# A change to a kernel

A Trainium2 kernel in raw Bass. Each change is traced through the code before it is run; then its result is given, and at the end why.

## The inputs

The reference program's inputs, by name, type and shape:

~~~text
x: float32 [32, 64, 256]
ctx_2048: float32 [32, 64, 256]
L0_attn_w_q: float32 [256, 2048]
L0_attn_b_q: float32 [2048]
L0_attn_w_k: float32 [256, 2048]
L0_attn_b_k: float32 [2048]
L0_attn_w_v: float32 [256, 2048]
L0_attn_b_v: float32 [2048]
L0_attn_w_o: float32 [2048, 256]
L0_attn_b_o: float32 [256]
L0_xattn_w: float32 [256]
L0_xattn_u: float32 [256]
L0_ffn_gate_w: float32 [16, 256]
L0_ffn_expert_up_w: float32 [16, 352, 256]
L0_ffn_expert_down_w: float32 [16, 256, 176]
L0_ffn_shared_up_w: float32 [704, 256]
L0_ffn_shared_down_w: float32 [256, 352]
L1_attn_Wq: float32 [256, 256]
L1_attn_Wk: float32 [256, 256]
L1_attn_Wv: float32 [256, 256]
L1_attn_Wout: float32 [256, 256]
L1_attn_lambda_q1: float32 [8]
L1_attn_lambda_k1: float32 [8]
L1_attn_lambda_q2: float32 [8]
L1_attn_lambda_k2: float32 [8]
L1_attn_rms_weight: float32 [16]
L1_xattn_decay: float32 []
L1_xattn_W_in: float32 [256, 256]
L1_xattn_b_in: float32 [256]
L1_xattn_W_out: float32 [256, 256]
L1_xattn_b_out: float32 [256]
L1_xattn_gamma: float32 [256]
L1_xattn_beta: float32 [256]
L1_ffn_weight: float32 [256, 256]
L1_ffn_rram_variation: float32 [256, 256]
~~~

## The kernel

This version passes the check below. Parts that the changes do not touch are left out, as marked.

~~~python
import numpy as np
import concourse.bass as bass
from concourse import mybir
from contextlib import ExitStack
BATCH, SEQ, DIM = 32, 64, 256
P = 128
KC = DIM // P
TOK = 256
NBLK = BATCH * SEQ // TOK
TC = TOK // P
BB = TOK // SEQ
NEG = -1e38
H0, D0 = 16, 128
GH = 4
NGRP = H0 // GH
# ... lines 16 to 49 left out
def attention_and_wkv(nc, x, ctx_ch, w_qkv, w_o, b_qkv, b_o, wkv_wu, ident_h, mask_h, decay_h,
# ... lines 51 to 57 left out
    with ExitStack() as st:
# ... lines 59 to 65 left out
        w_hi = sb("w_hi", [P, NGRP, 3, KC, GW], f32r)
        w_lo = sb("w_lo", [P, NGRP, 3, KC, GW], f32r)
# ... lines 68 to 95 left out
        pt = sb("pt", [P, 2, TC * GH // 2, P])
        at_hi = sb("at_hi", [P, 2, GH // 2, TOK], f32r)
        at_lo = sb("at_lo", [P, 2, GH // 2, TOK], f32r)
        E2V, E2, EV, E, A, A2 = range(6)
        terms = sb("terms", [P, 6, NSEQ, SEQ1])
        kch = sb("kch", [P, NSEQ, SEQ1])
        decay = sb("decay", [P, NSEQ, SEQ1])
        top = sb("top", [P, NSEQ, SEQ1])
        vch = sb("vch", [P, NSEQ, SEQ])
        wu = sb("wu", [P, 2, KC])
        keep = sb("keep", [P, 2])
        time_w = sb("time_w", [P, SEQ])
        total_w = sb("total_w", [P, 1])
        csum = sb("csum", [P, NSEQ])
        PIECE, NSTG = KC * GW, 3
        stage = [terms[:, :, :, :].rearrange("p a b c -> p (a b c)")[:, n * PIECE:(n + 1) * PIECE]
                 for n in range(NSTG)]
        y_ch = terms[:, EV, :, :].rearrange("p g t -> p (g t)")[:, 0:NSEQ * SEQ]
        xk = xn
        p_proj = [pb(f"p_proj{n}", [P, 2 * TOK]) for n in range(2)]
        p_score = pb("p_score", [P, TC * GH, SEQ])
        p_pt = [pb(f"p_pt{n}", [P, TC * GH // 2, P]) for n in range(2)]
        p_pv = pb("p_pv", [P, GH // 2, TOK])
        p_out = pb("p_out", [P, TC, DIM])
        p_misc = pb("p_misc", [P, 2 * TOK])
        d_ident = sem("d_ident")
        d_const = sem("d_const")
        d_stage = [sem(f"d_stage{n}") for n in range(3)]
        d_x = sem("d_x")
        d_res = sem("d_res")
        d_ctx = sem("d_ctx")
        d_mid = sem("d_mid")
        s_set = sem("s_set")
        s_const16 = sem("s_const16")
        w_hi_done = sem("w_hi_done")
        w_lo_done = sem("w_lo_done")
        ln_var = sem("ln_var")
        ln_rstd = sem("ln_rstd")
        ln_done = sem("ln_done")
        ln_chain = sem("ln_chain")
        xt_done = sem("xt_done")
        xt_hi_done = sem("xt_hi_done")
        x_split = sem("x_split")
        qk_done = sem("qk_done")
        v_done = sem("v_done")
        qk_copied = sem("qk_copied")
        v_copied = sem("v_copied")
        scores_done = sem("scores_done")
        sm_chain = sem("sm_chain")
        shift_done = sem("shift_done")
        exp_done = sem("exp_done")
        inv_done = sem("inv_done")
        probs_ready = sem("probs_ready")
        t_done = sem("t_done")
        pt_copied = sem("pt_copied")
        pv_done = sem("pv_done")
        at_hi_done = sem("at_hi_done")
        at_split = sem("at_split")
        wo_done = sem("wo_done")
        res_ready = sem("res_ready")
        x1_ready = sem("x1_ready")
        kvar = sem("kvar")
        krs = sem("krs")
        k_norm = sem("k_norm")
        k_chain = sem("k_chain")
        kt_done = sem("kt_done")
        k_copied = sem("k_copied")
        wkv_chain = sem("wkv_chain")
        args_ready = sem("args_ready")
        wexp_done = sem("wexp_done")
        y_ready = sem("y_ready")
        keep_exp = sem("keep_exp")
        time_chain = sem("time_chain")
        c_weighed = sem("c_weighed")
        c_summed = sem("c_summed")
        d_csum = sem("d_csum")
        d_total = sem("d_total")
        c_chain = sem("c_chain")
        TIME_STEPS = 8
        HALVINGS = SEQ.bit_length() - 1
# ... lines 176 to 185 stand in the diff
                return qkv[:, g, o[0], :, :].rearrange("p a b -> p (a b)")
            return out[:, g * GH:g * GH + GH, :].rearrange("p a b -> p (a b)")
        block = st.enter_context(nc.Block())
        @block.sync
        def _(sp):
            def weights(n):
                wait(sp, w_lo_done, n - NSTG + 1)
                what, g, *o = PIECES[n]
                src = (w_qkv[:, g, o[0] * PIECE:(o[0] + 1) * PIECE] if what == "qkv"
                       else w_o[:, g * GH:g * GH + GH, :].rearrange("p h d -> p (h d)"))
                sp.dma_start(stage[n % NSTG], src).then_inc(d_stage[n % NSTG], 16)
            sp.dma_start(xin[:, :, :], x_blk[0]).then_inc(d_x, 16)
            sp.dma_start(ident[:, :], ident_h).then_inc(d_ident, 16)
            for n in range(NSTG):
                weights(n)
            sp.dma_start(b_col[:, :, :], b_qkv).then_inc(d_const, 16)
            sp.dma_start(mask16[:, :], mask_h).then_inc(d_const, 16)
            sp.dma_start(wu[:, :, :], wkv_wu).then_inc(d_const, 16)
            sp.dma_start(bo_row[:, :], b_o.partition_broadcast(P)).then_inc(d_const, 16)
            sp.dma_start(keep[:, 0:1], decay_h.partition_broadcast(P)).then_inc(d_const, 16)
            for n in range(NSTG, QKV_AT[2]):
                weights(n)
            def body(i, last):
                wait(sp, x1_ready, i)
                sp.dma_start(xres[:, :, :], x_blk[i]).then_inc(d_res, 16)
                if not last:
                    sp.wait_ge(ln_done, i + 1)
                    sp.dma_start(xin[:, :, :], x_blk[i + 1]).then_inc(d_x, 16)
            def wkv_load(i):
                wait(sp, y_ready, i)
                wait(sp, c_weighed, i)
                sp.dma_start(vch[:, :, :].rearrange("p (k b) t -> p k (b t)", k=KC),
                             ctx_blk[i]).then_inc(d_ctx, 16)
            def wkv_store(i):
                sp.wait_ge(x2_ready, i + 1)
                sp.dma_start(mid_blk[i], x1[:, :, :]).then_inc(d_mid, 16)
                sp.wait_ge(c_summed, i + 1)
                sp.dma_start(csum_blk[i], csum[:, :]).then_inc(d_csum, 16)
            body(0, False)
            for n in range(QKV_AT[2], len(PIECES)):
                weights(n)
            wkv_load(0)
            body(1, False)
            sp.wait_ge(time_chain, TIME_STEPS)
            sp.dma_start(ctx_total.rearrange("(a b) -> a b", a=1), total_w[0:1, :]).then_inc(d_total, 16)
            wkv_store(0)
            with sp.Fori(2, LAST) as i:
                wkv_load(i - 1)
                body(i, False)
                wkv_store(i - 1)
            wkv_load(LAST - 1)
            body(LAST, True)
            wkv_store(LAST - 1)
            wkv_load(LAST)
            wkv_store(LAST)
            sp.wait_ge(d_mid, 16 * NBLK)
            sp.wait_ge(d_csum, 16 * NBLK)
            sp.wait_ge(d_total, 16)
        @block.gpsimd
        def _(pool):
            pool.memset(probs[:, :, :], 0.0).then_inc(s_set, 1)
            pool.memset(half[:, :], -0.5).then_inc(s_set, 1)
            pool.wait_ge(s_set, 2)
            def norm_rstd(i):
                pool.wait_ge(ln_var, i + 1)
                pool.tensor_tensor(rstd[:, :], mv[:, :, 1], half[:, :], ALU.pow).then_inc(ln_rstd, 1)
            def k_rstd(i):
                pool.wait_ge(kvar, i + 1)
                pool.tensor_tensor(krstd[:, :], kmv[:, :, 1], half[:, :], ALU.pow).then_inc(krs, 1)
            def scale_probs(n):
                pool.wait_ge(inv_done, n + 1)
                wait(pool, t_done, 2 * n)
                for s in range(2):
                    r = slice(SEQ * s, SEQ * s + SEQ)
                    pool.tensor_tensor(
                        probs[r, :, SEQ * s:SEQ * s + SEQ], expd[r, :, :],
                        rowinv[r, :].unsqueeze(2).broadcast_to([SEQ, TC * GH, SEQ]), ALU.mult
                    ).then_inc(probs_ready, 1)
                    pool.wait_ge(probs_ready, 2 * n + s + 1)
            def residual(i):
# ... lines 266 to 284 left out
            def body(i, first, last):
                if not first:
# ... lines 287 to 290 left out
                for j in range(NGRP - 1 if last else NGRP):
                    scale_probs(NGRP * i + j + 1)
                    if j == 1 and not first:
# ... lines 294 to 305 left out
        def _(pe):
# ... lines 307 to 330 left out
            def project_v(n, g, c):
                pe.wait_ge(qk_copied, GH * n + 3 + c)
                for k in range(KC):
                    cols = slice(c * P, c * P + P)
                    mm = split3(p_proj[c][:, :], xt_hi[:, k, cols], xt_lo[:, k, cols],
                                w_hi[:, g, 2, k, :], w_lo[:, g, 2, k, :], k == 0, k == KC - 1)
                mm.then_inc(v_done, 1)
            def scores(n, par):
                pe.wait_ge(qk_copied, GH * (n + 1))
                wait(pe, shift_done, n)
                flat = p_score[:, :, :].rearrange("p a b -> p (a b)")
                nc.tensor.matmul(flat, ident16[:, :], mask16[:, :], start=True, stop=False,
                                 skip_group_check=True)
                for c in range(TC):
                    for hh in range(GH):
                        for s in range(2):
                            t0 = c * P + s * SEQ
                            mm = nc.tensor.matmul(
                                p_score[SEQ * s:SEQ * s + SEQ, c * GH + hh, :],
                                qk[:, par, hh, 0, t0:t0 + SEQ], qk[:, par, hh, 1, t0:t0 + SEQ],
                                start=False, stop=True, skip_group_check=True)
                mm.then_inc(scores_done, 1)
            def transpose_probs(n):
                pe.wait_ge(probs_ready, 2 * n + 2)
                wait(pe, pt_copied, 2 * n)
                for a in range(2):
                    for e in range(GH // 2):
                        for c in range(TC):
                            mm = nc.tensor.transpose(p_pt[a][:, e * TC + c, :],
                                                     probs[:, c * GH + a * 2 + e, :], ident[:, :])
                    mm.then_inc(t_done, 1)
            def mix_values(n, a, par):
                pe.wait_ge(pt_copied, 2 * n + a + 1)
                pe.wait_ge(v_copied, 2 * n + 2)
                wait(pe, at_split, 2 * n + a)
                for e in range(GH // 2):
                    for c in range(TC):
                        hh = a * 2 + e
                        mm = nc.tensor.matmul(p_pv[:, e, c * P:c * P + P],
                                              v[:, par, c, hh * D0:hh * D0 + D0],
                                              pt[:, a, e * TC + c, :], start=True, stop=True)
                mm.then_inc(pv_done, 1)
            def project_out(n, i, g, a):
                pe.wait_ge(at_split, 2 * n + a + 1)
                if g == 0 and a == 0:
                    wait(pe, x1_ready, i)
                for e in range(GH // 2):
                    h = g * GH + a * 2 + e
                    for c in range(TC):
                        cols = slice(c * P, c * P + P)
                        mm = split3(p_out[:, c, :], at_hi[:, a, e, cols], at_lo[:, a, e, cols],
                                    wo_hi[:, h, :], wo_lo[:, h, :],
                                    h == 0 and c == 0, h == H0 - 1)
                mm.then_inc(wo_done, 1)
            def ch_transpose(dst_sem, src):
                for c in range(TC):
                    for k in range(KC):
                        mm = nc.tensor.transpose(p_misc[:, k * TOK + c * P:k * TOK + c * P + P],
                                                 src[:, c, k * P:k * P + P], ident[:, :])
                mm.then_inc(dst_sem, 1)
            def k_transpose(i, x_done):
                pe.wait_ge(k_norm, i + 1)
                pe.wait_ge(x_split, x_done)
                wait(pe, x2_ready, i)
                ch_transpose(kt_done, xk)
            def y_transpose(i, x_done):
                pe.wait_ge(y_ready, i + 1)
                pe.wait_ge(x_split, x_done)
                for c in range(TC):
                    for k in range(KC):
                        mm = nc.tensor.matmul(p_misc[:, c * DIM + k * P:c * DIM + k * P + P],
                                              y_ch[:, k * TOK + c * P:k * TOK + c * P + P],
                                              ident[:, :], start=True, stop=True, is_transpose=True)
                mm.then_inc(yt_done, 1)
            def slot(i, j, first, last):
                m = NGRP * i + j
                nxt = (j + 2) % NGRP
                more = not (last and j >= 2)
                transpose_probs(m)
                if more:
# ... lines 411 to 417 stand in the diff
                    scores(m + 1, (j + 1) % 2)
                if j == 1 and not last:
                    x_transpose(i + 1)
                mix_values(m, 0, j % 2)
                if more:
                    project_qk(m + 2, nxt, 2)
                    project_qk(m + 2, nxt, 3)
                if j == 0 and not first:
                    k_transpose(i - 1, i + 1)
                if first:
                    pe.wait_ge(w_lo_done, OUT_AT[j])
# ... lines 429 to 434 stand in the diff
                    y_transpose(i - 1, i + 1 if last else i + 2)
                project_out(m, i, j, 1)
            def body(i, first, last):
                for j in range(NGRP):
                    slot(i, j, first, last)
            pe.wait_ge(d_ident, 16)
# ... lines 441 to 447 stand in the diff
                for c in range(TC):
                    project_v(g, g, c)
                if g == 0:
                    pe.wait_ge(s_const16, 1)
                    pe.wait_ge(d_const, 16 * 5)
                    scores(0, 0)
            body(0, True, False)
            body(1, False, False)
            with pe.Fori(2, LAST) as i:
                body(i, False, False)
            body(LAST, False, True)
            k_transpose(LAST, NBLK)
            y_transpose(LAST, NBLK)
        @block.scalar
        def _(act):
            def weights_hi(n):
                act.wait_ge(d_stage[n % NSTG], 16 * (n // NSTG + 1))
                nc.scalar.activation(piece(n, w_hi, wo_hi), stage[n % NSTG], ACT.Copy
                                     ).then_inc(w_hi_done, 1)
            def x_hi(i):
                act.wait_ge(xt_done, i + 1)
                wait(act, v_done, 2 * NGRP * i)
                nc.scalar.activation(xt_hi[:, :, :].rearrange("p a b -> p (a b)"), p_misc[:, :],
                                     ACT.Copy).then_inc(xt_hi_done, 1)
            def copy_qk(n, g, hh, par):
                act.wait_ge(qk_done, GH * n + hh + 1)
                if hh == 0:
                    wait(act, scores_done, n - 1)
                h = g * GH + hh
                for o in range(2):
                    ins = nc.scalar.activation(qk[:, par, hh, o, :],
                                               p_proj[hh % 2][:, o * TOK:o * TOK + TOK],
                                               ACT.Identity, bias=b_col[:, o, h:h + 1])
                ins.then_inc(qk_copied, 1)
            def exps(n):
                act.wait_ge(shift_done, n + 1)
                nc.scalar.activation(expd[:, :, :], shifted[:, :, :], ACT.Exp,
                                     scale=SCALE0).then_inc(exp_done, 1)
            def attn_hi(n, g, a):
                act.wait_ge(pv_done, 2 * n + a + 1)
                wait(act, wo_done, 2 * n + a - 1)
                for e in range(GH // 2):
                    h = g * GH + a * 2 + e
                    ins = nc.scalar.activation(at_hi[:, a, e, :], p_pv[:, e, :], ACT.Identity,
                                               bias=b_col[:, 2, h:h + 1])
                ins.then_inc(at_hi_done, 1)
            def wkv_k(i):
                act.wait_ge(kt_done, i + 1)
                wait(act, args_ready, i)
                nc.scalar.activation(kch[:, :, 1:SEQ1],
                                     p_misc[:, :].rearrange("p (g t) -> p g t", t=SEQ),
                                     ACT.Copy).then_inc(k_copied, 1)
            def wkv_exp(i):
                act.wait_ge(args_ready, i + 1)
                for a, b in ((E2, E2 + 1), (E, A2 + 1)):
                    args = terms[:, a:b, :, 1:SEQ1].rearrange("p a b t -> p (a b) t")
                    ins = nc.scalar.activation(args, args, ACT.Exp)
                ins.then_inc(wexp_done, 1)
            def body(i, first, last):
                for j in range(NGRP):
                    m = NGRP * i + j
                    nxt = (j + 2) % NGRP
                    more = not (last and j >= 2)
                    if more:
                        copy_qk(m + 2, nxt, 0, j % 2)
                        copy_qk(m + 2, nxt, 1, j % 2)
                    attn_hi(m, j, 0)
                    if more:
                        copy_qk(m + 2, nxt, 2, j % 2)
                    if not (last and j == NGRP - 1):
                        exps(m + 1)
                    if more:
                        copy_qk(m + 2, nxt, 3, j % 2)
# ... lines 521 to 527 stand in the diff
                        wkv_exp(i - 1)
                    if j == 1 and not last:
                        x_hi(i + 1)
            act.wait_ge(d_ident, 16)
            nc.scalar.activation(ident16[:, :], ident[:, :], ACT.Copy).then_inc(s_const16, 1)
            x_hi(0)
            for n in range(QKV_AT[0]):
                weights_hi(n)
            act.wait_ge(d_const, 16 * 5)
            nc.scalar.activation(keep[:, 1:2], keep[:, 0:1], ACT.Exp, scale=-1.0).then_inc(keep_exp, 1)
            for g in range(2):
                for hh in range(GH):
                    copy_qk(g, g, hh, g % 2)
                    if hh > 0:
# ... lines 542 to 548 stand in the diff
            with act.Fori(2, LAST) as i:
                body(i, False, False)
            body(LAST, False, True)
            wkv_k(LAST)
            wkv_exp(LAST)
        @block.vector
        def _(dve):
            LN_STEPS, K_STEPS, SM_STEPS, WKV_STEPS = 4, 4, 2, 15
            def stats(ch, src, dst_stat, dst_mv):
                ch.also(nc.vector.bn_stats(dst_stat[:, 0, :], src[:, 0, :]))
                ch(nc.vector.bn_stats(dst_stat[:, 1, :], src[:, 1, :]))
                nc.vector.nop(nofuse=True)
                ch.also(nc.vector.bn_aggr(dst_mv[:, 0, :], dst_stat[:, 0, :]))
                ch(nc.vector.bn_aggr(dst_mv[:, 1, :], dst_stat[:, 1, :]))
                ch.end()
            def norm_stats(i):
                dve.wait_ge(d_x, 16 * (i + 1))
                wait(dve, ln_done, i)
                ch = Chain(dve, ln_chain, i, LN_STEPS)
                stats(ch, xin, stat, mv)
                nc.vector.tensor_scalar(mv[:, :, 1], mv[:, :, 1], LN_EPS, None, ALU.add
                                        ).then_inc(ln_var, 1)
            def norm_apply(i, k_done):
                dve.wait_ge(ln_rstd, i + 1)
                wait(dve, kt_done, k_done)
                wait(dve, xt_done, i)
                for c in range(TC):
                    ins = nc.vector.tensor_scalar(xn[:, c, :], xin[:, c, :], mv[:, c, 0:1],
                                                  rstd[:, c:c + 1], ALU.subtract, ALU.mult)
                ins.then_inc(ln_done, 1)
            def weights_lo(n):
                dve.wait_ge(w_hi_done, n + 1)
                nc.vector.tensor_tensor(piece(n, w_lo, wo_lo), stage[n % NSTG],
                                        piece(n, w_hi, wo_hi).bitcast(f32), ALU.subtract
                                        ).then_inc(w_lo_done, 1)
            def x_lo(i):
                dve.wait_ge(xt_hi_done, i + 1)
                nc.vector.tensor_tensor(xt_lo[:, :, :].rearrange("p a b -> p (a b)"), p_misc[:, :],
                                        xt_hi[:, :, :].rearrange("p a b -> p (a b)").bitcast(f32),
                                        ALU.subtract).then_inc(x_split, 1)
            def copy_v(n, c, par):
                dve.wait_ge(v_done, 2 * n + c + 1)
                wait(dve, pv_done, 2 * (n - 1))
                nc.vector.tensor_copy(v[:, par, c, :], p_proj[c][:, :]).then_inc(v_copied, 1)
            def shift(n):
                dve.wait_ge(scores_done, n + 1)
                wait(dve, shift_done, n)
                ch = Chain(dve, sm_chain, n, SM_STEPS)
                ch(nc.vector.tensor_reduce(rowmax[:, :], p_score[:, :, :], AX.X, ALU.max))
                wait(dve, probs_ready, 2 * n)
                nc.vector.tensor_tensor(shifted[:, :, :], p_score[:, :, :],
                                        rowmax[:, :].unsqueeze(2).broadcast_to([P, TC * GH, SEQ]),
                                        ALU.subtract).then_inc(shift_done, 1)
            def sums(n):
                dve.wait_ge(exp_done, n + 1)
                wait(dve, inv_done, n)
                wait(dve, probs_ready, 2 * n)
                ch = Chain(dve, sm_chain, n, SM_STEPS)
                ch.n = 1
                ch(nc.vector.tensor_reduce(rowsum[:, :], expd[:, :, :], AX.X, ALU.add))
                nc.vector.reciprocal(rowinv[:, :], rowsum[:, :]).then_inc(inv_done, 1)
                ch.end()
            def copy_pt(n, a):
                dve.wait_ge(t_done, 2 * n + a + 1)
                wait(dve, pv_done, 2 * n + a - 1)
                nc.vector.tensor_copy(pt[:, a, :, :], p_pt[a][:, :, :]).then_inc(pt_copied, 1)
            def attn_lo(n, g, a):
                dve.wait_ge(at_hi_done, 2 * n + a + 1)
                for e in range(GH // 2):
                    h = g * GH + a * 2 + e
                    ins = nc.vector.scalar_tensor_tensor(
                        out=at_lo[:, a, e, :], in0=p_pv[:, e, :], scalar=b_col[:, 2, h:h + 1],
                        in1=at_hi[:, a, e, :].bitcast(f32), op0=ALU.add, op1=ALU.subtract)
                ins.then_inc(at_split, 1)
            def take_out(i):
                dve.wait_ge(wo_done, 2 * NGRP * (i + 1))
                dve.wait_ge(res_ready, i + 1)
                wait(dve, d_mid, 16 * i)
                nc.vector.tensor_tensor(x1[:, :, :], p_out[:, :, :], xres[:, :, :], ALU.add
                                        ).then_inc(x1_ready, 1)
# ... lines 629 to 669 left out
                ins.then_inc(args_ready, 1)
            def wkv_scan(i):
                dve.wait_ge(wexp_done, i + 1)
                dve.wait_ge(d_ctx, 16 * (i + 1))
                ch = Chain(dve, wkv_chain, i, WKV_STEPS)
                ch.n = 7
                ch.also(nc.vector.tensor_tensor(terms[:, EV, :, 1:SEQ1], terms[:, E, :, 1:SEQ1],
                                                vch[:, :, :], ALU.mult))
                ch(nc.vector.tensor_tensor(terms[:, E2V, :, 1:SEQ1], terms[:, E2, :, 1:SEQ1],
                                           vch[:, :, :], ALU.mult))
                ch.also(nc.vector.tensor_tensor_scan(flat(terms[:, E2V]), flat(terms[:, A2]),
                                                     flat(terms[:, E2V]), 0.0, ALU.mult, ALU.add))
                ch(nc.vector.tensor_tensor_scan(flat(terms[:, E2]), flat(terms[:, A2]),
                                                flat(terms[:, E2]), 0.0, ALU.mult, ALU.add))
            def wkv_mix(i):
                ch = Chain(dve, wkv_chain, i, WKV_STEPS)
                ch.n = 11
                ch(nc.vector.tensor_tensor(terms[:, A2, :, 1:SEQ1], terms[:, E2, :, 0:SEQ],
                                           terms[:, A, :, 1:SEQ1], ALU.mult))
                ch(nc.vector.tensor_tensor(terms[:, A, :, 1:SEQ1], terms[:, E2V, :, 0:SEQ],
                                           terms[:, A, :, 1:SEQ1], ALU.mult))
                ch(nc.vector.tensor_tensor(terms[:, A:, :, 1:SEQ1], terms[:, A:, :, 1:SEQ1],
                                           terms[:, EV:EV + 2, :, 1:SEQ1], ALU.add))
            def wkv_y(i):
                ch = Chain(dve, wkv_chain, i, WKV_STEPS)
                ch.n = 14
                ch(nc.vector.reciprocal(terms[:, A2, :, 1:SEQ1], terms[:, A2, :, 1:SEQ1]))
                nc.vector.tensor_tensor(y_ch.rearrange("p (g t) -> p g t", t=SEQ),
                                        terms[:, A, :, 1:SEQ1], terms[:, A2, :, 1:SEQ1],
                                        ALU.mult).then_inc(y_ready, 1)
                ch.end()
            def time_weights():
                ch = Chain(dve, time_chain, 0, TIME_STEPS)
                one, kk, g = (top[:, n, 0:SEQ] for n in range(3))
                ch(nc.vector.memset(one, 1.0))
                dve.wait_ge(keep_exp, 1)
                ch(nc.vector.tensor_scalar(keep[:, 1:2], keep[:, 1:2], 1.0, None, ALU.add))
                ch(nc.vector.reciprocal(keep[:, 1:2], keep[:, 1:2]))
                ch(nc.vector.tensor_scalar(kk, one, keep[:, 1:2], None, ALU.mult))
                ch(nc.vector.tensor_tensor_scan(g, kk, one, 0.0, ALU.mult, ALU.add))
                ch(nc.vector.tensor_scalar(g, g, 1.0 / SEQ, None, ALU.mult))
                ch(nc.vector.tensor_reduce(total_w[:, :], g, AX.X, ALU.add))
                ch(nc.vector.tensor_copy(time_w[:, :], top[:, 2, SEQ - 1::-1]))
                ch.end()
            def wkv_add(i):
                dve.wait_ge(yt_done, i + 1)
                nc.vector.tensor_tensor(x1[:, :, :], x1[:, :, :],
                                        p_misc[:, :].rearrange("p (c d) -> p c d", c=TC),
                                        ALU.add).then_inc(x2_ready, 1)
            def reset_columns():
                dve.wait_ge(w_lo_done, len(PIECES))
                nc.vector.memset(terms[:, :, :, :], 0.0).then_inc(s_set, 1)
                nc.vector.memset(kch[:, :, :], NEG).then_inc(s_set, 1)
                nc.vector.memset(decay[:, :, :], NEG).then_inc(s_set, 1)
                dve.wait_ge(s_set, 5)
                for k in range(KC):
                    nc.vector.tensor_scalar(per_seq(decay, k), terms[:, 0, 0:BB, 0:SEQ], wu[:, 0, k:k + 1],
                                            None, ALU.add).then_inc(s_set, 1)
                dve.wait_ge(s_set, 7)
            def body(i, first, last):
                for j in range(NGRP):
                    m = NGRP * i + j
                    more = not (last and j >= 2)
                    copy_pt(m, 0)
                    copy_pt(m, 1)
                    if j == 0:
                        if not first:
                            k_stats(i - 1)
                            k_apply(i - 1, i + 1)
                    if not (last and j == NGRP - 1):
                        shift(m + 1)
                    attn_lo(m, j, 0)
                    if j == 0 and not last:
                        norm_stats(i + 1)
                        norm_apply(i + 1, i)
                    if j == 1 and not first:
                        wkv_args(i - 1)
                    if not (last and j == NGRP - 1):
                        sums(m + 1)
                    if j == 3 and not first:
# ... lines 750 to 771 stand in the diff
            x_lo(0)
            for n in range(QKV_AT[0]):
                weights_lo(n)
            dve.wait_ge(d_const, 16 * 5)
            for g in range(2):
                weights_lo(QKV_AT[g])
                weights_lo(QKV_AT[g] + 1)
                for c in range(TC):
                    copy_v(g, c, g % 2)
                weights_lo(QKV_AT[g] + 2)
# ... lines 782 to 788 stand in the diff
            with dve.Fori(2, LAST) as i:
                body(i, False, False)
            body(LAST, False, True)
            k_stats(LAST)
            k_apply(LAST, NBLK)
            wkv_args(LAST)
            wkv_scan(LAST)
            wkv_mix(LAST)
            wkv_y(LAST)
            wkv_add(LAST)
def experts_and_layer1(nc, x_mid, ctx_sum, ctx_total, summary, w_in, b_in, w_out, b_out, w_up,
                       w_down, gate, sel_h, w_qk, w_v, w_wo, lambdas, rms_col, gamma, beta, w_ffn,
                       rope_h, bd_mask_h, circ_h, ident_h, mask_h, out):
    f32, f32r, bf16 = mybir.dt.float32, mybir.dt.float32r, mybir.dt.bfloat16
    ALU, ACT, AX = mybir.AluOpType, mybir.ActivationFunctionType, mybir.AxisListType
    mid_blk = x_mid.rearrange("(i c p) d -> i p c d", c=TC, p=P)
    out_blk = out.rearrange("(i c p) d -> i p c d", c=TC, p=P)
    sum_blk = summary.rearrange("(i c s) d -> i s c d", c=TC, s=2)
    with ExitStack() as st:
        def sb(name, shape, dt=f32):
            return st.enter_context(nc.sbuf_tensor("b_" + name, shape, dt))
        def pb(name, shape, dt=f32):
            return st.enter_context(nc.psum_tensor("b_" + name, shape, dt))
        def sem(name):
            return st.enter_context(nc.semaphore("b_" + name))
        up_hi = sb("up_hi", [P, FT, 2, KC, P], f32r)
        up_lo = sb("up_lo", [P, FT, 2, KC, P], f32r)
        down = sb("down", [P, FT, DIM])
        gate_w = sb("gate_w", [P, KC, NEXP])
        sel = sb("sel", [96, FT, P], bf16)
        qk_w = sb("qk_w", [P, 4, KC, DIM])
        v_w = sb("v_w", [P, KC, DIM])
        wo_w = sb("wo_w", [P, KC, DIM])
        ffn_w = sb("ffn_w", [P, 3, KC, DIM], bf16)
        ident = sb("ident", [P, P])
        ident16 = sb("ident16", [P, P], bf16)
        mask16 = sb("mask16", [P, USUB * SEQ], bf16)
        rope_t = sb("rope_t", [P, 2, SEQ])
        bd_mask = sb("bd_mask", [P, USUB])
        circ = sb("circ", [P, P])
        gamma_r = sb("gamma_r", [P, DIM])
        beta_r = sb("beta_r", [P, DIM])
        lam = sb("lam", [P, 4, D1])
        lam_s = sb("lam_s", [P, 4])
        neg_lam = sb("neg_lam", [P, 1])
        rms_c = sb("rms_c", [P, 1])
        half = sb("half", [P, 2 * H1])
        xin = sb("xin", [P, TC, DIM])
        xres = sb("xres", [P, TC, DIM])
        xnm = sb("xnm", [P, TC, DIM])
        xtn = sb("xtn", [P, KC, TOK])
        xt_hi = sb("xt_hi", [P, KC, TOK], f32r)
        xt_lo = sb("xt_lo", [P, KC, TOK], f32r)
        col_w = sb("col_w", [P, 2, TOK])
        act_w = sb("act_w", [P, 2, 2, TOK])
        lg_t = sb("lg_t", [NEXP, TOK])
        lg = sb("lg", [P, TC, NEXP])
        r2 = sb("r2", [P, 5, TC])
        gpad = sb("gpad", [P, TC, 16])
        grep = sb("grep", [P, TC, 16])
        gtop = sb("gtop", [P, TC, 8])
        gsel = sb("gsel", [P, TC, 8])
        gmask = sb("gmask", [P, TC, 4])
        epad = sb("epad", [P, TC, 24])
        erep = sb("erep", [P, TC, 24])
        etop = sb("etop", [P, TC, 8])
        esel = sb("esel", [P, TC, 8])
        cw = sb("cw", [P, TC, NEXP])
        cw16 = sb("cw16", [P, TC, 3, 32], bf16)
        cw_t = sb("cw_t", [96, TOK], bf16)
        nstat = sb("nstat", [P, 5, TC, 6])
        nmv = sb("nmv", [P, 5, TC, 2])
        nrs = sb("nrs", [P, 5, TC])
        x3 = sb("x3", [P, TC, DIM])
        x4 = sb("x4", [P, TC, DIM])[:, :, :]
        att = sb("att", [P, TC, DIM])
        xt1 = sb("xt1", [P, KC, TOK])
        bc = sb("bc", [P, TC, DIM])
        rope = sb("rope", [P, 2, TOK])
        q_bd = sb("q_bd", [P, 4, TC, P])
# ... lines 869 to 902 left out
        names = """d_early d_sel d_proj d_sum proj_done rows_t cols_ready rows_ready f_done f_read
            f_chain g_read c_read d_const d_w0 d_w1 d_x d_res d_bc d_out s_set set_chain const16
            w_hi_done w_lo_done pre_done pre_read g_done u_done c_done tanh_done t_done a_done
# ... lines 906 to 969 left out
        def _(sp):
            def weights(p):
                w = slice(2 * p, min(2 * p + 2, FT))
                n = (w.stop - w.start) * TW
                wait(sp, S["w_lo_done"], p - 1)
# ... lines 975 to 1124 left out
        def _(pe):
# ... lines 1126 to 1208 left out
            def moe_first(i, p):
                pe.wait_ge(S["w_lo_done"], p + 1)
# ... lines 1211 to 1213 left out
                if p in (3, 5):
                    n = (3, 5).index(p)
# ... lines 1216 to 1437 left out
        def _(dve):
# ... lines 1439 to 1677 left out
            def weights_lo(p):
                dve.wait_ge(S["w_hi_done"], p + 1)
                w = slice(2 * p, min(2 * p + 2, FT))
                nc.vector.tensor_tensor(up_lo[:, w].rearrange("p a b c d -> p (a b c d)"),
                                        stage[p % 2][:, 0:(w.stop - w.start) * TW],
                                        up_hi[:, w].rearrange("p a b c d -> p (a b c d)").bitcast(f32),
                                        ALU.subtract).then_inc(S["w_lo_done"], 1)
            def moe_first(i, p):
                moe(i, p)
                if p + 2 < NPAIR:
                    weights_lo(p + 2)
# ... lines 1689 to 1692 left out
                if p in (3, 5):
                    n = (3, 5).index(p)
# ... lines 1695 to 1703 left out
            for what, in PRE:
                if what in pres:
                    pres[what](0)
                if what in ("pre_soft", "pre_top"):
                    weights_lo(0 if what == "pre_soft" else 1)
# ... lines 1709 to 1720 left out
def lay_out(inputs):
# ... lines 1722 to 1728 left out
    w = w.reshape(3, KC, P, NGRP, GH * D0).transpose(2, 3, 0, 1, 4)
    put("w_qkv", w.reshape(P, NGRP, -1))
# ... lines 1731 to 1806 left out
~~~

## The check

Each version is built for the chip and then run in the instruction-level simulator with its race detector on. The run must end, and the outputs must be finite and agree with the reference within bounds. A version can fail by a data race, a semaphore race, a deadlock, NaN or inf, wrong values, a read of memory that it has not written, or a refusal by the build. The simulator fills memory that was never written with NaN and refuses most reads of bytes that still belong to an earlier tile.

## Change 1, to the kernel above

~~~diff
--- before.py
+++ after.py
@@ -176,10 +176,13 @@
         yt_done = sem("yt_done")
         x2_ready = sem("x2_ready")
         LAST = NBLK - 1
-        PIECES = [("qkv", g, o) for g in range(3) for o in range(3)] + [("out", 0)]
+        PIECES = [("qkv", g, o) for g in range(3) for o in range(3)]
+        PIECES.insert(-1, ("out", 0))
         PIECES += [("qkv", 3, o) for o in range(3)] + [("out", 1), ("out", 2), ("out", 3)]
         QKV_AT = [PIECES.index(("qkv", g, 2)) + 1 for g in range(NGRP)]
+        QK_AT = [PIECES.index(("qkv", g, 1)) + 1 for g in range(NGRP)]
         OUT_AT = [PIECES.index(("out", g)) + 1 for g in range(NGRP)]
+        SPLIT = [QKV_AT[2]] + OUT_AT[1:]
         def piece(n, qkv, out):
             what, g, *o = PIECES[n]
             if what == "qkv":
@@ -411,7 +414,7 @@
                     if nxt == 0:
                         pe.wait_ge(x_split, i + 2)
                     if first and j < 2:
-                        pe.wait_ge(w_lo_done, QKV_AT[nxt])
+                        pe.wait_ge(w_lo_done, QK_AT[nxt])
                     project_qk(m + 2, nxt, 0)
                     project_qk(m + 2, nxt, 1)
                 if not (last and j == NGRP - 1):
@@ -429,6 +432,8 @@
                 project_out(m, i, j, 0)
                 mix_values(m, 1, j % 2)
                 if more:
+                    if first and j < 2:
+                        pe.wait_ge(w_lo_done, QKV_AT[nxt])
                     project_v(m + 2, nxt, 0)
                     project_v(m + 2, nxt, 1)
                 if j == 3 and not first:
@@ -441,7 +446,7 @@
             x_transpose(0)
             pe.wait_ge(x_split, 1)
             for g in range(2):
-                pe.wait_ge(w_lo_done, QKV_AT[g] - 1)
+                pe.wait_ge(w_lo_done, QK_AT[g])
                 for hh in range(GH):
                     project_qk(g, g, hh)
                 pe.wait_ge(w_lo_done, QKV_AT[g])
@@ -521,7 +526,7 @@
                     if j == 0 and not first:
                         wkv_k(i - 1)
                     if first and j < NGRP - 1:
-                        for n in range(OUT_AT[j], OUT_AT[j + 1]):
+                        for n in range(SPLIT[j], SPLIT[j + 1]):
                             weights_hi(n)
                     attn_hi(m, j, 1)
                     if j == 1 and not first:
@@ -542,7 +547,7 @@
                         weights_hi(QKV_AT[g] + hh - 1)
                 if g == 0:
                     exps(0)
-            for n in range(QKV_AT[2], OUT_AT[0]):
+            for n in range(QKV_AT[1] + 3, QKV_AT[2]):
                 weights_hi(n)
             body(0, True, False)
             body(1, False, False)
@@ -750,22 +755,22 @@
                         wkv_y(i - 1)
                     if j == 2 and not first:
                         wkv_scan(i - 1)
-                    if first and j < NGRP - 1:
-                        for n in range(OUT_AT[j], OUT_AT[j + 1]):
-                            weights_lo(n)
-                    if first and j == NGRP - 1:
-                        reset_columns()
-                        time_weights()
                     attn_lo(m, j, 1)
                     if more:
                         copy_v(m + 2, 0, j % 2)
                         copy_v(m + 2, 1, j % 2)
+                    if first and j < NGRP - 1:
+                        for n in range(SPLIT[j], SPLIT[j + 1]):
+                            weights_lo(n)
                     if j == 2 and not first:
                         wkv_mix(i - 1)
                     if j == 1 and not last:
                         x_lo(i + 1)
                     if j == 3 and not first:
                         wkv_add(i - 1)
+                    if first and j == NGRP - 1:
+                        reset_columns()
+                        time_weights()
                 take_out(i)
             norm_stats(0)
             norm_apply(0, 0)
@@ -782,7 +787,7 @@
                 if g == 0:
                     shift(0)
                     sums(0)
-            for n in range(QKV_AT[2], OUT_AT[0]):
+            for n in range(QKV_AT[1] + 3, QKV_AT[2]):
                 weights_lo(n)
             body(0, True, False)
             body(1, False, False)
~~~

### Trace

1. The diff, hunk by hunk, no judgement.
 - Tables: `PIECES.insert(-1, ("out", 0))` reorders the weight pieces. `QK_AT` and `SPLIT` are new.
 - PE slot, first wait: `w_lo_done` threshold goes from `QKV_AT[nxt]` to `QK_AT[nxt]`.
 - PE slot, before `project_v`: a new wait on `QKV_AT[nxt]` for the first block, j < 2.
 - PE prologue: `QKV_AT[g] - 1` becomes `QK_AT[g]`.
 - ACT body: the `weights_hi` range becomes `SPLIT[j]..SPLIT[j+1]`, its place kept before `attn_hi(m, j, 1)`.
 - ACT prologue: the last range becomes `QKV_AT[1] + 3..QKV_AT[2]`.
 - DVE body: `weights_lo` moves behind `attn_lo(m, j, 1)` and both `copy_v`. `reset_columns` and `time_weights` move behind `wkv_add`.
 - DVE prologue: the same range as ACT. The weight waits and splits use the semaphores `w_hi_done`, `w_lo_done` and `d_stage`; their buffers are `stage` (an alias of `terms`), `w_hi`, `w_lo`, `wo_hi` and `wo_lo`.

2. Table values. The nine qkv pieces are indices 0 to 8, and `insert(-1, ...)` places the new element before the last one. The order is 0-2 for g0, 3-5 for g1, 6 = (qkv,2,0), 7 = (qkv,2,1), 8 = (out,0), 9 = (qkv,2,2), 10-12 for g3, 13 = out1, 14 = out2, 15 = out3. So `QKV_AT` = [3, 6, 10, 13], `QK_AT` = [2, 5, 8, 12], `OUT_AT` = [9, 14, 15, 16] and `SPLIT` = [10, 14, 15, 16]. The old tables were `QKV_AT` = [3, 6, 9, 13] and `OUT_AT` = [10, 14, 15, 16].

3. Is each piece split exactly once, in order? DVE prologue: 0-2, then for g=0 pieces 3, 4, 5, for g=1 pieces 6, 7, 8, then `range(9, 10)` gives 9. Body 0: j=0 gives 10-13, j=1 gives 14, j=2 gives 15. ACT: 0-2, then `QKV_AT[g] + hh - 1` gives 3, 4, 5 and 6, 7, 8, then 9, then the same body ranges. Both lists are 0 to 15 in sequence, so counts and pieces agree.

4. Are the PE thresholds sufficient? Slot 0 projects q,k of g2 after count 8, which covers 6 and 7. `OUT_AT[0]` = 9 covers piece 8, read by `project_out(0,0,0,0)`. The new wait of 10 covers piece 9, the v weights, before `project_v(2, 2, 0)`. Slot 1 asks for 12, covering 10 and 11, then 14 for out1, then 13 for v of g3, already met. Every read of weights lies behind its count.

5. Does the PE prologue change? `QK_AT[0]` = 2 and `QK_AT[1]` = 5 equal the old `QKV_AT[g] - 1`. Nothing changes there.

6. SP now sends pieces 3 to 9 before `body(0, False)`. Piece 9 carries `wait(sp, w_lo_done, n - NSTG + 1)` with 7. `weights_lo(6)` stands in the DVE prologue for g=1 and needs `weights_hi(6)`, which ACT issues after `copy_qk(1,1,1)`. That needs `project_qk(1, 1, 1)` behind count 5, and pieces 0 to 4 are split by the first half of the g=0 trip. `weights_lo(5)` needs `weights_hi(5)` at hh=3 of g=0, which depends on nothing from body 0. Piece 9 is sent, and SP then passes `ln_done` ≥ 1 and goes on to pieces 10 to 15.

7. Stage slots in body 0. The thresholds on SP are: n=10 waits 8, n=11 waits 9, n=12 waits 10, n=13 waits 11. The prologue on DVE ends with `w_lo_done` = 10. So 10, 11 and 12 can be loaded, filling all three slots, while 13 must wait until `weights_lo(10)` has finished reading `stage[1]`. The definition of `wait` is left out; its calls give a threshold that is passed only when not positive, and 11 is positive.

8. Where does each engine stand at j=0 of block 0? ACT order: `copy_qk(2,2,0)`, `copy_qk(2,2,1)`, `attn_hi(0,0,0)`, `copy_qk(2,2,2)`, `exps(1)`, `copy_qk(2,2,3)`, then `weights_hi` of 10, 11, 12, 13, then `attn_hi(0,0,1)`. `weights_hi(13)` waits `d_stage[1]` ≥ 16 * (13 // 3 + 1) = 80. Slot 1 takes pieces 1, 4, 7, 10 and 13, so 80 needs the fifth load, piece 13 itself.

9. DVE order at the same j: `copy_pt(0,0)`, `copy_pt(0,1)`, `shift(1)`, `attn_lo(0,0,0)`, `norm_stats(1)`, `norm_apply(1,0)`, `sums(1)`, `attn_lo(0,0,1)`, two `copy_v`, and only then `weights_lo(10)`. `attn_lo(0,0,1)` opens with `dve.wait_ge(at_hi_done, 2 * n + a + 1)`, that is 2. The first increment comes from `attn_hi(0,0,0)`, the second only from `attn_hi(0,0,1)`.

10. Do these waits close a ring? ACT is held at `weights_hi(13)` until piece 13 lands. SP is held before piece 13 until `w_lo_done` ≥ 11. The eleventh increment is `weights_lo(10)` on DVE, which stands behind `attn_lo(0,0,1)`. That waits for `at_hi_done` ≥ 2 from `attn_hi(0,0,1)`, which stands behind `weights_hi(13)` on ACT. The Trainium skill's tensor engine page says ACT and DVE are strict FIFO, so neither can pass the blocked instruction. No other code increments `w_lo_done`, `at_hi_done` or `d_stage[1]` in the printed lines. The ring is closed on every schedule.

11. Did the earlier placement avoid this? There `weights_lo` of 10 to 13 stood before `attn_lo(0,0,1)`, so DVE could retire 10 while ACT was still before `attn_hi(0,0,1)`. The move took away exactly that; four pieces against `NSTG` = 3 slots make it matter. At j=1 and j=2 there is a single piece (14, then 15), with thresholds 12 and 13 already met by the preceding trip, so those would not block.

12. `reset_columns` behind `copy_v` and `wkv_add`: block 0 has `first` true, so `wkv_add` is skipped, and `dve.wait_ge(w_lo_done, len(PIECES))` still guards the memset of `terms` against stage readers. No wkv step uses `terms` before block 1, so this move is harmless.

13. Could a race be met before the stop? PE reads of weights are behind their counts (step 4), and stage reuse is behind `w_lo_done` (step 7). Nothing found competes. The forecast is a stop in block 0, slot 0, with ACT at `weights_hi(13)`, SP before piece 13 and DVE at `attn_lo(0,0,1)`; PE then stalls too, on `at_split`.

Verdict before the run: it deadlocks (chance of passing: 2 in 100).

### Result

The version deadlocked.

~~~text
DeadlockException: Deadlock detected!
simulate(): machine quiescent with 34 timeline(s) still parked — deadlock:
  core 0 I-187: parked on SemWait { wait: SyncWait { sync_type: semaphore, id: 128, ant_name: Some("a_inv_done"), wait_mode: sem_ge_imm, wait_value: Some(3), wait_reg: None }, receive_overhead_ns: 8 }
  core 0 I-2850: parked on SemWait { wait: SyncWait { sync_type: semaphore, id: 103, ant_name: Some("a_d_stage1"), wait_mode: sem_ge_imm, wait_value: Some(80), wait_reg: None }, receive_overhead_ns: 8 }
  core 0 I-3393: parked on SemWait { wait: SyncWait { sync_type: semaphore, id: 133, ant_name: Some("a_at_hi_done"), wait_mode: sem_ge_imm, wait_value: Some(2), wait_reg: None }, receive_overhead_ns: 7 }
  core 0 I-705: parked on SemWait { wait: SyncWait { sync_type: semaphore, id: 134, ant_name: Some("a_at_split"), wait_mode: sem_ge_imm, wait_value: Some(2), wait_reg: None }, receive_overhead_ns: 29 }
[cut]
~~~

## Trying a fix

Step 10 found this ring: a_d_stage1 at 80 is ACT's wait for piece 13, a_at_hi_done at 2 is DVE's `attn_lo(0,0,1)`, and a_at_split at 2 is PE's. SP's line is cut. ACT must release `attn_hi(m, j, 1)` before the splits, matching DVE's new order.

~~~diff
--- before.py
+++ after.py
@@ -526,8 +526,8 @@
                     if j == 0 and not first:
                         wkv_k(i - 1)
+                    attn_hi(m, j, 1)
                     if first and j < NGRP - 1:
                         for n in range(SPLIT[j], SPLIT[j + 1]):
                             weights_hi(n)
-                    attn_hi(m, j, 1)
                     if j == 1 and not first:
                         wkv_exp(i - 1)
~~~

`attn_hi(0,0,1)` needs only counts reached in the prologue, so DVE reaches `weights_lo(10)` and SP can send piece 13. Slot 1 then finds 12, 13 and 14 supplied by j=0, and slots 2 and 3 find 15 and 16 supplied one trip earlier. `x_hi` still follows the splits and DVE matches it with `x_lo`. The piece order and every count stay; the left-out lines are the remaining risk. Chance of passing: 92 in 100.

The patched version passed the check.

The run confirms that the ring is gone; the patched version was not run on a chip. It cures the fault and keeps every move of the change. It gives up the early ACT splits: in block 0 they now start after `attn_hi(m, j, 1)`. The forecast's "needs only counts reached in the prologue" is false: `attn_hi(0,0,1)` waits for `pv_done` ≥ 2, which `mix_values(0, 1, 0)` supplies in slot 0.

## Why change 1 failed

The rule is that an in-order engine must not wait for a slot's refill ahead of the increment that another engine awaits before it frees that slot for the refill. It comes from the code's waits plus the skill page's strict FIFO for ACT and DVE; the same waits would hang a chip (not run). Before the change, `weights_lo` stood before `attn_lo(m, j, 1)`, so DVE freed the slot without needing `attn_hi(m, j, 1)`.

The trace in hindsight. The forecast of a deadlock was right. Step 10 decided it, on the counts of steps 7 to 9, and those hold. The tables of step 2, the piece order of step 3 and the thresholds of step 4 recount correctly. Step 7 rested on the left-out `wait` helper, read from its calls; the stop fits that reading. Step 13 named PE's stall; the message also shows a wait on `inv_done`, likely Pool's `scale_probs(2)`, a follower that the step did not name. The failing run does not test step 12 on `reset_columns`; the patched version keeps that move and passed.

To carry over. When a consumer loop that frees staging slots is moved past a wait on another engine, compare the pieces taken in one trip with the number of slots. If there are more pieces than slots, check that the engine feeding the wait does not itself stand behind a piece whose load needs a slot freed in that same trip.
